# A change to a kernel

A Trainium2 kernel in raw Bass. Each change is traced through the code before it is run; then its result is given, and at the end why.

## The inputs

From the reference program:

~~~python
kernel_name = 'mk_prb_d1_jaxref_r4_e54384'
_drawn_inputs = setup_inputs
def setup_inputs(seed: int=0):
    np.random.seed(seed)
    _w = jnp.asarray
    def _L0_attn_setup():
        import jax, jax.numpy as jnp
        import numpy as np
        NUM_HEADS = 16
        ROPE_BASE = 10000.0
        def _rotate_half(x):
            xr = x.reshape(*x.shape[:-1], -1, 2)
            x1, x2 = (xr[..., 0], xr[..., 1])
            return jnp.stack((-x2, x1), axis=-1).reshape(x.shape)
        def _rope(x):
            hd = x.shape[-1]
            n = x.shape[-2]
            inv_freq = 1.0 / ROPE_BASE ** (jnp.arange(0, hd, 2, dtype=jnp.float32) / hd)
            freqs = jnp.outer(jnp.arange(n, dtype=jnp.float32), inv_freq)
            freqs = jnp.repeat(freqs, 2, axis=-1)
            return x * jnp.cos(freqs) + _rotate_half(x) * jnp.sin(freqs)
        key = jax.random.key(seed)
        k0, k1, k2 = jax.random.split(key, 3)
        B, N, D = (2, 512, 256)
        X = jax.random.normal(k0, (B, N, D), jnp.float32)
        Wqkv = jax.random.normal(k1, (D, 3 * D), jnp.float32) * D ** (-0.5)
        Wout = jax.random.normal(k2, (D, D), jnp.float32) * D ** (-0.5)
        bout = jnp.zeros((D,), jnp.float32)
        return {'X': X, 'Wqkv': Wqkv, 'Wout': Wout, 'bout': bout}
    _L0_attn_in = _L0_attn_setup()
    def _L0_ffn_setup():
        import jax, jax.numpy as jnp
        import numpy as np
        NUM_TRUE = 8
        NUM_NULL = 2
        NUM_EXPERTS = NUM_TRUE + NUM_NULL
        TOP_K = 2
        key = jax.random.key(seed)
        k0, k1, k2 = jax.random.split(key, 3)
        B, S, D = (4, 512, 256)
        inputs = jax.random.normal(k0, (B, S, D), dtype=jnp.float32)
        gate_w = jax.random.normal(k1, (NUM_EXPERTS, D), dtype=jnp.float32) * 0.02
        gate_b = jnp.zeros((NUM_EXPERTS,), dtype=jnp.float32)
        expert_w = jax.random.normal(k2, (NUM_TRUE, D, D), dtype=jnp.float32) * 0.02
        expert_b = jnp.zeros((NUM_TRUE, D), dtype=jnp.float32)
        return {'inputs': inputs, 'gate_w': gate_w, 'gate_b': gate_b, 'expert_w': expert_w, 'expert_b': expert_b}
    _L0_ffn_in = _L0_ffn_setup()
    _d = {'L0_attn_X': _L0_attn_in['X'], 'L0_attn_Wqkv': _L0_attn_in['Wqkv'], 'L0_attn_Wout': _L0_attn_in['Wout'], 'L0_attn_bout': _L0_attn_in['bout'], 'L0_ffn_gate_w': _L0_ffn_in['gate_w'], 'L0_ffn_gate_b': _L0_ffn_in['gate_b'], 'L0_ffn_expert_w': _L0_ffn_in['expert_w'], 'L0_ffn_expert_b': _L0_ffn_in['expert_b']}
    _x0 = _d['L0_attn_X']
    _d['L0_attn_X'] = jax.random.normal(jax.random.fold_in(jax.random.key(seed), 1), (2, 2048, 256), dtype=_x0.dtype)
    del _x0
    return _d
def setup_inputs(seed=0):
    import zlib
    import numpy as np
    out = dict(_drawn_inputs(seed))
    spreads = {'L0_attn_bout': (0.0, 0.1), 'L0_ffn_gate_b': (0.0, 0.1), 'L0_ffn_expert_b': (0.0, 0.1)}
    factors = {}
    for name, (base, spread) in spreads.items():
        noise = np.random.default_rng([zlib.crc32(name.encode()), seed]).standard_normal(out[name].shape)
        drawn = base * np.exp(spread * noise) if base else spread * noise
        out[name] = jnp.asarray(drawn.astype(out[name].dtype))
    for name, factor in factors.items():
        out[name] = (out[name] * factor).astype(out[name].dtype)
    return out
~~~

## The kernel

This version passes the check below. Parts that the changes do not touch are left out, as marked.

~~~python
from contextlib import ExitStack
import numpy as np
import concourse.bass as bass
from concourse import mybir
ALU = mybir.AluOpType
ACT = mybir.ActivationFunctionType
AX = mybir.AxisListType
F32 = mybir.dt.float32
BF16 = mybir.dt.bfloat16
U32 = mybir.dt.uint32
F16 = mybir.dt.float16
P = 128
B, N, D = 2, 2048, 256
HEADS, HD = 16, 16
EXPERTS, GATES = 8, 10
# ... lines 16 to 18 left out
TT = N // P
TILES = B * TT
CH = 512
CT = CH // P
CHUNKS = N // CH
QKT = 2 * D // P
HG = 4
GROUPS = B * HEADS // HG
# ... lines 27 to 29 left out
SIDES = 2
PAIRS = HG // SIDES
ROW0 = P // SIDES
PR = 3 * HD
MR = 2
# ... lines 35 to 38 left out
ONE = 1
# ... lines 40 to 42 left out
def load_heads(engine, qk_s, into, of, parts, chunks, g, done):
    for a in range(SIDES):
        hs = slice(a * PAIRS, (a + 1) * PAIRS)
        for n, p in enumerate(parts):
            for odd in range(2):
                at = a * ROW0 + n * HD + odd * (HD // 2)
                engine.dma_start(into[at:at + HD // 2, chunks, :, :].rearrange("r c q n -> r c (q n)"),
                                 qk_s[of, p, chunks, odd, g, :, hs, :].rearrange("c d q n -> d c (q n)")).then_inc(done, 16)
Q_PARTS, K_PARTS = (0, 0, 1), (0, 1, 0)
LOADS = 3 * SIDES * 2
def project(nc, x, wqk, wvg, we, be, bout, gb, cos, sin, qk_s, v_s, we_s, be_s, xd, ys, acc, xn, escale, idx, unscale, etab, bo,
            hot, ge, eye, later, identf, identh, lane, number, at, Qs, Ks):
    with ExitStack() as ctx:
        sb = lambda n, s, d=F32: ctx.enter_context(nc.sbuf_tensor(n, s, d))
        sems = []
        def sem(n):
            sems.append(ctx.enter_context(nc.semaphore(n)))
            return sems[-1]
        pair = lambda n: [sem(f"{n}{i}") for i in range(2)]
# ... lines 62 to 108 left out
        psT = ctx.enter_context(nc.psum_tensor("psT", [P, 2, CH], F32))
        psQ = ctx.enter_context(nc.psum_tensor("psQ", [P, 2, CH], F32))
        psV = ctx.enter_context(nc.psum_tensor("psV", [P, CT, CH], F32))
        x_in = [ctx.enter_context(nc.semaphore(f"x_in{i}")) for i in range(B * CHUNKS)]
        w2_in = [ctx.enter_context(nc.semaphore(f"w2_in{i}")) for i in range(2)]
        be_in = ctx.enter_context(nc.semaphore("be_in"))
# ... lines 115 to 130 left out
        e_stored = pair("e_stored")
# ... lines 132 to 135 left out
        v_stored = pair("v_stored")
# ... lines 137 to 158 left out
        tables = sem("tables")
# ... lines 160 to 164 left out
        LAST = NB * CHUNKS - 1
        block = ctx.enter_context(nc.Block())
        @block.sync
        def _(sp):
            def load_x(s, into):
                j, b = divmod(s, NB)
                sp.dma_start(acc[:, b * TT + j * CT:b * TT + (j + 1) * CT, :],
# ... lines 172 to 185 left out
            for s in range(4, NB * CHUNKS):
# ... lines 187 to 194 left out
            def stores(s, j, b):
# ... lines 196 to 203 left out
            for j in range(CHUNKS):
                for b in range(NB):
                    e = 2 * j + b
                    sp.wait_ge(xn_ok, ONE + e + 1)
                    sp.dma_start(xd[(b * TT + j * CT) * P:(b * TT + (j + 1) * CT) * P, :].rearrange("(t p) d -> p t d", p=P),
                                 xn[:, b * TT + j * CT:b * TT + (j + 1) * CT, :]).then_inc(spare, 16)
                    stores(e, j, b)
# ... lines 211 to 213 left out
            for b in range(2):
                sp.wait_ge(v_stored[b], ONE + 16 * CHUNKS)
                sp.wait_ge(e_stored[b], ONE + 16 * EXPERTS // 2)
            for k in range(QKT):
                sp.wait_ge(part_stored[k], ONE + 16 * NB * CHUNKS)
# ... lines 219 to 221 left out
            sp.wait_ge(spare, ONE + 16 * (2 + NB * CHUNKS))
        @block.gpsimd
        def _(pool):
# ... lines 225 to 255 left out
            nc.gpsimd.iota(lane[:, :], pattern=[[1, P]], base=0, channel_multiplier=0,
                           allow_small_or_imprecise_dtypes=True).then_inc(tables, 1)
            for i in range(2):
                nc.gpsimd.iota(number[:, i * TT:(i + 1) * TT], pattern=[[P, TT]], base=-i * TT * P, channel_multiplier=1,
                               allow_small_or_imprecise_dtypes=True).then_inc(tables, 1)
# ... lines 261 to 266 left out
            nc.gpsimd.memset(identf[:, :], 0.0).then_inc(pool_b, 1)
            nc.gpsimd.memset(identh[:, :], 0.0).then_inc(pool_b, 1)
            pool.wait_ge(pool_b, ONE + 4)
            for a in range(SIDES):
                rows = slice(a * ROW0, (a + 1) * ROW0)
                for i in range(2):
                    pool.wait_ge(const_b, ONE + 2 * (2 * a + i))
                    nc.gpsimd.affine_select(out=later[rows, i, :], in_=later[rows, i, :], compare_op=ALU.is_ge, fill=LOW,
                                            base=i * ROW0, pattern=[[-1, P]], channel_multiplier=1).then_inc(const_b, 1)
                    pool.wait_ge(const_b, ONE + 2 * (2 * a + i) + 1)
                    nc.gpsimd.affine_select(out=eye[rows, i, :], in_=eye[rows, i, :], compare_op=ALU.not_equal, fill=1.0,
                                            base=i * ROW0, pattern=[[-1, P]], channel_multiplier=1).then_inc(const_b, 1)
            pool.wait_ge(const_b, ONE + 4 * SIDES)
            for unit in (identf, identh):
                nc.gpsimd.affine_select(out=unit[:, :], in_=unit[:, :], compare_op=ALU.not_equal, fill=1.0, base=0,
                                        pattern=[[-1, P]], channel_multiplier=1).then_inc(const_b, 1)
            pool.wait_ge(const_b, ONE + 4 * SIDES + 2)
# ... lines 284 to 301 left out
            for j in range(CHUNKS):
# ... lines 303 to 315 left out
        def _(act):
# ... lines 317 to 323 left out
            def copy_v(s, j, b):
# ... lines 325 to 330 left out
                nc.scalar.activation(lg[:, bass.ds(b * TT + j * CT, CT), :], psV[:, :, D:D + GATES], ACT.Copy,
                                     scale=g_scale).then_inc(lg_ok, 1)
            def normal_x(s, j, b):
                act.wait_ge(less_ok, ONE + s + 1)
                for t in range(CT):
                    tile = j * CT + b * TT + t
                    ins = nc.scalar.activation(xn[:, tile, :], acc[:, tile, :], ACT.Identity, bias=less[b][:, t:t + 1],
# ... lines 338 to 348 left out
            for parts, whole, cols, of in QKV_PARTS:
                nc.scalar.activation(parts[:, 0, :, cols], whole[:, :, cols], ACT.Copy, scale=wscale[:, of:of + 1]
# ... lines 351 to 383 left out
            for j in range(CHUNKS):
                body(j, j == 0, j == CHUNKS - 1)
# ... lines 386 to 391 left out
            load_heads(act, qk_s, Ks[0], 1, K_PARTS, slice(0, CHUNKS), 0, ahead_in)
            load_heads(act, qk_s, Qs[0], 0, Q_PARTS, slice(0, CHUNKS), 0, ahead_in)
        @block.vector
        def _(dve):
            def tile_of(j, b, t):
                return acc[:, bass.ds(j * CT + b * TT + t, 1), :].rearrange("p o d -> p (o d)")
# ... lines 398 to 418 left out
            def scales(at, cols, ps):
                nc.vector.tensor_reduce(wexp[:, cols], ps, AX.X, ALU.max).then_inc(w_step, 1)
                dve.wait_ge(w_step, ONE + at + 1)
                nc.vector.tensor_scalar_max(wexp[:, cols], wexp[:, cols], 1e-28).then_inc(w_step, 1)
                dve.wait_ge(w_step, ONE + at + 2)
                nc.vector.tensor_single_scalar(wexp[:, cols].bitcast(U32), wexp[:, cols].bitcast(U32), 0x7F800000,
                                               ALU.bitwise_and).then_inc(w_step, 1)
                dve.wait_ge(w_step, ONE + at + 3)
                nc.vector.tensor_scalar_mul(unscale[:, cols], wexp[:, cols], 2.0 ** -14 / XSCALE).then_inc(w_step, 1)
                nc.vector.tensor_scalar(wscale[:, cols].bitcast(U32), wexp[:, cols].bitcast(U32), -1.0,
                                        float((2 * 127 + 14) << 23), ALU.mult, ALU.add).then_inc(w_step, 1)
            def max_qkv():
                for whole, cols, of in ((wqk_sb, slice(0, 2 * D), OF_QK), (wvg_sb, slice(0, D), OF_V),
                                        (wvg_sb, slice(D, D + GATES), OF_G)):
                    ins = nc.vector.tensor_reduce(wmax[:, of:of + 1], whole[:, :, cols], AX.XY, ALU.max,
# ... lines 434 to 438 left out
            def scale_qkv():
# ... lines 440 to 443 left out
                for n, (parts, whole, cols, of) in enumerate(QKV_PARTS):
                    dve.wait_ge(wh_ok, ONE + n + 1)
                    nc.vector.scalar_tensor_tensor(out=parts[:, 1, :, cols], in0=whole[:, :, cols],
                                                   scalar=wscale[:, of:of + 1], in1=parts[:, 0, :, cols],
# ... lines 448 to 514 left out
            for j in range(CHUNKS):
                body(j, j == 0, j == CHUNKS - 1)
# ... lines 517 to 566 left out
            ahead = psV[:, 0, 0:TILES * EXPERTS].rearrange("p (t e) -> p t e", e=EXPERTS)
            dve.wait_ge(exp_ok, ONE + 1)
            step(nc.vector.tensor_tensor(lg[:, :, true], ahead, row(first[:, 0, :], EXPERTS), ALU.add))
# ... lines 570 to 583 left out
            step(nc.vector.tensor_copy(at[:, :, :], cut[:, :, :]))
# ... lines 585 to 591 left out
        def _(pe):
            def transposes(s, j, b):
                pe.wait_ge(xn_ok, ONE + s + 1)
                pe.wait_ge(xl_ok, ONE + KC * s)
                for k in range(KC):
                    for t in range(CT):
                        ins = pe.transpose(psT[:, k, t * P:(t + 1) * P], xn[:, j * CT + b * TT + t, k * P:(k + 1) * P],
# ... lines 599 to 605 left out
            def values(s, b):
                pe.wait_ge(lg_ok, ONE + s)
                for t in range(CT):
                    rows = slice(t * P, (t + 1) * P)
                    product(psV[:, t, 0:D + GATES], lambda x, w, k: xp[b][:, x, k, rows], lambda x, w, k: wvp[:, w, k, :]
                            ).then_inc(vg_ps, 1)
            def queries(s, b, q):
                pe.wait_ge(rope_ok[(q + 2) % QKT], ONE + s + q // 2)
                cols = slice(q * P, (q + 1) * P)
                product(psQ[:, q % 2, :], lambda x, w, k: wqp[:, w, k, cols], lambda x, w, k: xp[b][:, x, k, :]
# ... lines 616 to 639 left out
            for j in range(CHUNKS):
                body(j, j == CHUNKS - 1)
# ... lines 642 to 656 left out
def attend(nc, qk_s, v_s, we_s, be_s, xd, ys, wout, escale, idx, unscale, etab, Qs, Ks, Vs, xn, acc, hot, ge, eye, later, identf,
           identh, wo, on, wsel, bo, second, lane, number, at):
    with ExitStack() as ctx:
        sb = lambda n, s, d=F32: ctx.enter_context(nc.sbuf_tensor(n, s, d))
        sems = []
        def sem(n):
            sems.append(ctx.enter_context(nc.semaphore(n)))
            return sems[-1]
        pair = lambda n: [sem(f"{n}{i}") for i in range(2)]
        each = lambda n, m: [[sem(f"{n}{i}{c}") for c in range(m)] for i in range(2)]
        NPR = 4
# ... lines 668 to 679 left out
        minus = flat[:, 13 * CH:14 * CH].bitcast(F16).rearrange("p (q n) -> p q n", q=PAIRS)
        joined = [flat[:, (14 + i) * CH:(15 + i) * CH].bitcast(BF16).rearrange("p (a n) -> p a n", a=SIDES) for i in range(2)]
        probs = [sb(f"probs{i}", [P, HG, CH]) for i in range(NPR)]
        ones = sb("ones", [P, CH], F16)
        MQ = HG * CT
        KB = CHUNKS
        blk = sb("blk", [P, CHUNKS * MQ, KB])
        nm = sb("nm", [P, SIDES, MQ // SIDES])
# ... lines 688 to 698 left out
        SB = 3
        psS = ctx.enter_context(nc.psum_tensor("psS", [P, SB, CH], F32))
        psP = ctx.enter_context(nc.psum_tensor("psP", [P, 2, 2 * CH], F32))
        psO = ctx.enter_context(nc.psum_tensor("psO", [P, CH], F32))
        q_in = each("q_in", 2)
        k_in = each("k_in", 2)
        v_in = pair("v_in")
        m_in = each("m_in", CHUNKS)
        blank = ctx.enter_context(nc.semaphore("blank"))
        one_rows = sem("one_rows")
        s_ps = sem("s_ps")
        s_read = [sem(f"s_read{i}") for i in range(SB)]
# ... lines 711 to 714 left out
        HALVES = SIDES
        item_ps = pair("item_ps")
        item_ok = pair("item_ok")
# ... lines 718 to 720 left out
        lists_ok = sem("lists_ok")
        ids_step = sem("ids_step")
        ids_ok = sem("ids_ok")
        x_got = [ctx.enter_context(nc.semaphore(f"x_got{i}")) for i in range(2)]
        x_high = sem("x_high")
        x_split = sem("x_split")
        e_in = pair("e_in")
        y_stored = pair("y_stored")
        y_in = [ctx.enter_context(nc.semaphore(f"y_in{i}")) for i in range(2)]
        gate_step_b = sem("gate_step_b")
        bout_ok = sem("bout_ok")
# ... lines 732 to 740 stand in the diff
            whole = [(i / (CT * c - 1), i) for i in range(CT * c)]
            return [kt for _, kt in sorted(whole + [((d + 0.1) / CT, CT * c + d) for d in range(CT)])]
        units = [(c, kt) for c in WALK for kt in tiles(c)]
        NU = len(units)
        diag = [kt - CT * c if kt >= CT * c else None for c, kt in units]
        q0s = [0 if d is None else d * P for d in diag]
        ends = [u for u in range(NU) if u == NU - 1 or units[u + 1][0] != units[u][0]]
        HEAD = [i % SIDES * PAIRS + i // SIDES for i in range(HG)]
        PV0 = ONE + NPR
        DG = sum(d is not None for d in diag)
        MLOADS = 16 * SIDES
        def of_chunk(ahead, c):
            head, full = [], []
            for qt in range(c * CT, c * CT + CT):
                w = (qt % CT + 1) * P
                if 2 * w <= CH:
                    head.append(("q", ahead, qt, 0, PAIRS, c, w, True))
                else:
                    head += [("q", ahead, qt, p, 1, c, w, True) for p in range(PAIRS)]
                full += [("q", ahead, qt, p, 1, kc, CH, False) for kc in range(c) for p in range(PAIRS)]
# ... lines 761 to 763 left out
        def with_m(chunks, carried):
            seq = []
            for ahead, c in chunks:
                its = of_chunk(ahead, c)
# ... lines 768 to 770 left out
                carried = (ahead, c)
            return seq
        first_order = with_m([(1, 3), (1, 0)], None)
        JOINED = CHUNKS - 1
        joins = [x for x in first_order if x[0] == "q" and not x[7] and x[5] == 0]
        first_items = [x for x in first_order if not (x[0] == "q" and not x[7] and x[5] == 1)]
        NF = len(first_items)
        EG = MTILES_USED // 2 // 4
        PE_ORDER = {
# ... lines 780 to 790 left out
            "behind": (
# ... lines 792 to 803 left out
        def order_of(kind):
# ... lines 805 to 808 left out
            order, ns, nv, half, pairs = [], SB, 0, None, dict(x=0, y=0, r=0)
# ... lines 810 to 827 left out
            assert not queue and not outs and nv == NU and ns == NU * HG + (SB if more else 0)
            assert kind != "experts" or pairs == dict(x=EG, y=EG, r=0)
            return order
        KINDS = ("plain", "route", "experts", "behind", "last")
        orders = {kind: order_of(kind) for kind in KINDS}
        KIND = ["plain", "route"] + ["experts"] * 4 + ["behind", "last"]
        def is_item(order, at):
            x = order[at]
            return x[0] in "mor" or x[0] == "q" and any(y[:-1] == x[:-1] for y in order[:at])
        lists = {kind: [x for at, x in enumerate(orders[kind]) if is_item(orders[kind], at)] for kind in KINDS}
        NI = {kind: len(lists[kind]) for kind in KINDS}
        assert all(NI[kind] % 2 == 0 for kind in ("plain", "route", "experts", "behind"))
# ... lines 840 to 844 left out
        for i in range(SB):
            NTH["s", 0, 0, i] = len(NTH)
        for g in range(GROUPS):
            for x in orders[KIND[g]]:
                if x[0] == "s":
                    NTH[("s", g) + x[1:] if x[1] < NU else ("s", g + 1, 0, x[2])] = len(NTH)
                elif x[0] in "xy":
                    NTH[x[0], EG * (g - 2) + x[1]] = len(NTH)
        def wait_read(engine, k):
            engine.wait_ge(s_read[k % SB], ONE + k // SB + 1)
        BEFORE = [sum(NI[kind] // 2 for kind in KIND[:g]) for g in range(GROUPS)]
        def uses(g, n):
            return BEFORE[g] + (NF + n) // 2
        def pair_of(g, i):
            return (EG * (g - 2) + i) % 2, (EG * (g - 2) + i) // 2
# ... lines 860 to 866 stand in the diff
            HC = CHUNKS // 2
            def load_q(g, r, half):
                load_heads(sp, qk_s, Qs[r], 0, Q_PARTS, slice(half * HC, (half + 1) * HC), g, q_in[r][half])
            def load_k(g, r, half):
                load_heads(sp, qk_s, Ks[r], 1, K_PARTS, slice(half * HC, (half + 1) * HC), g, k_in[r][half])
            def load_v(g, r, half):
                ts = slice(half * HC * CT, (half + 1) * HC * CT)
                w = g % (HEADS // HG) * HG * VW
                sp.dma_start(Vs[r][:, ts, :], v_s[g // (HEADS // HG), :, ts, w:w + HG * VW]).then_inc(v_in[r], 16)
            def load(g, r, half):
# ... lines 877 to 879 left out
            def store_m(slot, count, turn, r, c):
                sp.wait_ge(item_ok[slot], ONE + count + 1)
                for a in range(SIDES):
                    sp.dma_start(Qs[r][a * ROW0 + PR:a * ROW0 + PR + MR, c, :, :].rearrange("r q n -> r (q n)"),
                                 nmT[turn % 2][a * MROWS // SIDES:(a + 1) * MROWS // SIDES, :]).then_inc(m_in[r][c], 16)
# ... lines 885 to 895 left out
            for r in range(2):
                for a in range(SIDES):
                    sp.dma_start(Ks[r][a * ROW0 + PR:a * ROW0 + PR + MR, :, :, :].rearrange("r c q n -> r (c q) n"),
                                 ones[0:MR, :].unsqueeze(1).to_broadcast([MR, CHUNKS * PAIRS, CH])
# ... lines 900 to 902 left out
            n = first_items.index(("m", 1, 3))
# ... lines 904 to 907 left out
            for g in range(GROUPS):
# ... lines 909 to 911 left out
                for at, x in enumerate(order):
# ... lines 913 to 921 left out
                    elif x[0] == "pv" and x[1] in ends and units[x[1]][0] in FREED and g < GROUPS - 2:
                        u = x[1]
                        sp.wait_ge(pv_ok, PV0 + NU * g + u + 1)
# ... lines 925 to 931 left out
                    n += is_item(order, at)
            sp.wait_ge(wo_in, ONE + 16)
        @block.gpsimd
        def _(pool):
            for every in sems:
                pool.sem_inc(every, PV0 if every is pv_ok else ONE)
            def mask(g, u):
                for h in range(HG):
                    wait_read(pool, NTH["s", g, u, h])
                v = probs[u % NPR][:, :, q0s[u]:q0s[u] + P]
# ... lines 942 to 951 left out
            def tables(n):
                nc.gpsimd.tensor_scalar(at_row[:, n, :], lane[:, :], at[:, 1, n:n + 1], None, ALU.is_equal
                                        ).then_inc(lists_ok, 1)
                t = n % TILES
                nc.gpsimd.tensor_scalar(at_tile[:, n, :], lane[:, 0:MTILES], at[:, 0, n:n + 1], number[:, t:t + 1],
                                        ALU.is_equal, ALU.mult).then_inc(lists_ok, 1)
# ... lines 958 to 961 left out
                                                 ).then_inc(x_got[n % 2], 16)
            def split(n):
                pool.wait_ge(x_got[n % 2], 16 * 2 * (n // 2 + 1))
                if n >= 2:
                    pool.wait_ge(s_ps, ONE + NTH["x", n - 2] + 1)
                rows = xt[n % 2].rearrange("p t d -> p (t d)")
                nc.gpsimd.tensor_copy(xs[n % 2][:, 0, :], rows).then_inc(x_high, 1)
                pool.wait_ge(x_high, ONE + n + 1)
                nc.gpsimd.tensor_tensor(xs[n % 2][:, 1, :], rows, xs[n % 2][:, 0, :], ALU.subtract).then_inc(x_split, 1)
                if n + 2 < MTILES_USED // 2:
# ... lines 972 to 978 stand in the diff
                    split(0)
                for x in [("s", 0, i) for i in range(SB)] + orders[KIND[g]]:
                    if x[0] == "s" and x[2] == HG - 1 and x[1] < NU:
                        u = x[1]
                        if diag[u] is not None:
# ... lines 984 to 990 stand in the diff
                        if g == 1 and u == ends[1]:
                            pool.wait_ge(ids_ok, ONE + 1)
                            for i in range(2):
                                nc.gpsimd.memset(bt[i], 0.0).then_inc(bt_ok, 1)
                            for n in range(2):
                                fetch(n)
                        if (g, u) in fetched:
                            passed(g, u)
                            if fetched[g, u] == (0, 0):
                                for i in range(2):
                                    pool.wait_ge(y_stored[i], ONE + 16 * EG * 2)
                                    pool.wait_ge(e_in[i], ONE + 16 * LOADS_E * EG * 2)
                            elif fetched[g, u] == (0, 1):
                                pool.wait_ge(pv_ok, PV0 + NU * g)
# ... lines 1005 to 1010 left out
        def _(act):
            exp_scale = act.alloc_register("exp_scale")
            act.reg_load(exp_scale, escale[0:1, 0:1].bitcast(U32))
            def body(g):
                    order = orders[KIND[g]]
                    def copy_out(n):
                        act.wait_ge(pv_ok, PV0 + NU * g + ends[n] + 1)
                        act.wait_ge(r_ok, ONE + max(CHUNKS * g + n - 1, 0))
                        nc.scalar.copy(ot[n % 2][:, :], psO[:, :]).then_inc(o_copied, 1)
                    def probabilities(u, i):
                        h, k, q0 = HEAD[i], NTH["s", g, u, i], q0s[u]
                        if i == 0:
                            act.wait_ge(pv_ok, PV0 + NU * g + u + 1 - NPR)
                        act.wait_ge(s_ps, ONE + k + 1)
                        nc.scalar.activation(probs[u % NPR][:, h, q0:CH], psS[:, k % SB, q0:CH], ACT.Exp,
                                             scale=exp_scale).then_inc(s_read[k % SB], 1)
                        if i == HG - 1 and u - COPY_LAG in ends:
                            copy_out(ends.index(u - COPY_LAG))
                        if i == HG - 1 and u == NU - 1:
                            copy_out(CHUNKS - 1)
                    for i in range(SB):
                        probabilities(0, i)
                    for x in order:
                        if x[0] == "s" and x[1] < NU:
                            probabilities(x[1], x[2])
                        elif x[0] in "xy":
                            k = NTH[x[0], EG * (g - 2) + x[1]]
                            buf, before = pair_of(g, x[1])
                            act.wait_ge(s_ps, ONE + k + 1)
                            if x[0] == "x":
                                nc.scalar.copy(xT[buf].rearrange("p w n -> p (w n)"), psS[:, k % SB, :].bitcast(F16)
                                               ).then_inc(s_read[k % SB], 1)
                            else:
                                act.wait_ge(y_stored[buf], ONE + 16 * before)
                                nc.scalar.copy(yt[buf], psS[:, k % SB, :]).then_inc(s_read[k % SB], 1)
            for a in range(SIDES):
# ... lines 1047 to 1057 stand in the diff
                body(g)
        @block.vector
        def _(dve):
            MS = 3
            def parts(turn, c, waits):
                at = MS * turn
                for slot, count in waits:
                    dve.wait_ge(item_ok[slot], ONE + count + 1)
                halves = nmp[:, 0:MROWS].rearrange("p (a i m) -> p a i m", a=SIDES, i=MR)
                nc.vector.tensor_reduce(nm[:, :, :].rearrange("p a m -> p (a m)"), blk[:, c * MQ:(c + 1) * MQ, :], AX.X,
                                        ALU.max, negate=True).then_inc(m_step, 1)
                dve.wait_ge(m_step, ONE + at + 1)
                nc.vector.tensor_scalar_mul(halves[:, :, 0, :], nm[:, :, :], MSCALE).then_inc(m_step, 1)
                dve.wait_ge(m_step, ONE + at + 2)
                nc.vector.scalar_tensor_tensor(out=halves[:, :, 1, :], in0=nm[:, :, :], scalar=MSCALE,
                                               in1=halves[:, :, 0, :], op0=ALU.mult, op1=ALU.subtract
                                               ).then_inc(m_step, 1)
            def reduce(item, slot):
                qt, p, np_, kc, w = item[2:7]
                row = qt // CT * MQ + p * CT + qt % CT
                if np_ == 1:
                    out = blk[:, row:row + MQ // SIDES + 1:MQ // SIDES, kc]
                    src = psP[:, slot, :].rearrange("p (a n) -> p a n", a=SIDES)[:, :, 0:w]
                else:
                    out = blk[:, row:row + (HG - 1) * CT + 1:CT, kc]
                    src = psP[:, slot, :].rearrange("p (a q n) -> p (a q) n", a=SIDES, q=PAIRS)[:, :, 0:w]
# ... lines 1084 to 1090 stand in the diff
                                                         in1=apart(n)[:, a, :], scale=1.0, scalar=LOW, op0=ALU.add,
                                                         op1=ALU.max, accum_out=blk[:, row, 0:1])
                ins.then_inc(item_ok[slot], 1)
            def turned(slot, turn):
                nc.vector.tensor_copy(nmT[turn % 2][:, :], psP[0:MROWS, slot, :].bitcast(F16)[:, 0:P]).then_inc(item_ok[slot], 1)
            def normalise(j, r, n, c, slot):
                at = CHUNKS * (2 * j + r) + n
                t = psP[:, slot, 0:CH].rearrange("p (t h w) -> p t h w", t=CT, h=HG)
                nc.vector.reciprocal(rs[:, n % 2, :, :], t[:, :, :, HD]).then_inc(r_ok, 1)
                dve.wait_ge(r_ok, ONE + at + 1)
                dst = on[:, bass.ds(j, 1), c * CT:(c + 1) * CT, r * GR:(r + 1) * GR].rearrange("p o t (h w) -> p (o t) h w", h=HG)
                nc.vector.tensor_tensor(dst, t[:, :, :, 0:HD],
                                        rs[:, n % 2, :, :].unsqueeze(3).to_broadcast([P, CT, HG, HD]), ALU.mult
                                        ).then_inc(item_ok[slot], 1)
# ... lines 1105 to 1110 left out
            for n, item in enumerate(first_items):
                dve.wait_ge(item_ps[n % 2], ONE + HALVES * (n // 2 + 1))
                if item[0] == "m":
                    turned(n % 2, 0)
                    continue
                if item in joins:
                    reduce_joined(item, n % 2, joins.index(item))
                else:
                    reduce(item, n % 2)
                c = item[2] // CT
                if not any(x[0] == "q" and x[2] // CT == c for x in first_items[n + 1:]):
                    parts((3, 0).index(c), c, [(k % 2, k // 2) for k in (n - 1, n)])
            def list_rows(i, slot, count):
                ps = psP[:, slot, 0:MTILES]
                if i == 0:
                    nc.vector.tensor_copy(listed, ps).then_inc(item_ok[slot], 1)
                    dve.wait_ge(item_ok[slot], ONE + count + 1)
                    dve.sem_inc(carrier, 1)
                    return
                nc.vector.tensor_tensor(listed, ps, listed, ALU.add).then_inc(item_ok[slot], 1)
                dve.wait_ge(item_ok[slot], ONE + count + 1)
# ... lines 1132 to 1170 left out
            def add_first():
                dve.wait_ge(y_in[0], 16 * TILES)
                dve.wait_ge(bout_ok, ONE + TILES)
                for t in range(TILES):
                    nc.vector.scalar_tensor_tensor(out=acc[:, t, :], in0=xn[:, t, :], scalar=wsel[:, 0, t:t + 1],
                                                   in1=acc[:, t, :], op0=ALU.mult, op1=ALU.add).then_inc(added, 1)
            for g in range(GROUPS):
# ... lines 1178 to 1181 left out
                for n, item in enumerate(items):
                    slot = slot_of(n)
                    dve.wait_ge(item_ps[slot], ONE + HALVES * (uses(g, n) + 1))
                    if item[0] == "r":
                        list_rows(item[1], slot, uses(g, n))
                    elif item[0] == "q":
                        reduce(item, slot)
                        key = (item[1], item[2] // CT)
# ... lines 1190 to 1193 left out
                    elif item[0] == "m":
                        ahead, c = item[1:]
# ... lines 1196 to 1203 left out
                        turned(slot, M_TURN[item[1:]])
                    else:
                        normalise(j, r, WALK.index(item[2]), item[2], slot)
# ... lines 1207 to 1210 left out
        def _(pe):
            def sides(rows):
                return [slice(a * ROW0, a * ROW0 + rows) for a in range(SIDES)]
            def scores_q(item, a, slot, r):
                qt, p0, np_, kc, w, last = item[2:8]
                t, rows, all_rows = qt % CT, slice(a * ROW0, a * ROW0 + PR), slice(a * ROW0, (a + 1) * ROW0)
                for p in range(p0, p0 + np_):
                    at = a * CH + (p - p0) * (CH // np_)
                    ins = pe.matmul(psP[:, slot, at:at + w], Qs[r][rows, qt // CT, p, t * P:(t + 1) * P],
                                    Ks[r][rows, kc, p, 0:w], start=True, stop=True)
                    for i in range(2 if last else 0):
                        ins = pe.matmul(psP[:, slot, at + w - P:at + w], eye[all_rows, i, :], later[all_rows, i, :],
                                        start=False, stop=True, skip_group_check=True)
                ins.then_inc(item_ps[slot], 1)
            def turn_m(slot, turn):
                pe.wait_ge(m_step, ONE + 3 * (turn + 1))
                pe.sem_inc(carrier, 1)
                pe.transpose(psP[:, slot, :].bitcast(F16)[:, 0:P], nmp[:, :], identh[:, :]
                             ).then_inc(item_ps[slot], HALVES)
            def arrived(count, r, of_q, of_k):
                count -= r == 0
                for half in of_q:
                    pe.wait_ge(q_in[r][half], ONE + 16 * LOADS * count)
                for half in of_k:
                    pe.wait_ge(k_in[r][half], ONE + 16 * LOADS * count)
# ... lines 1236 to 1250 stand in the diff
                    turn_m(n % 2, 0)
# ... lines 1252 to 1259 stand in the diff
                rows = slice(a * ROW0, a * ROW0 + PR + MR)
                if i == 0 and kt == 0:
                    pe.wait_ge(m_in[r][c], ONE + MLOADS * (j + 1))
                pe.wait_ge(s_read[k % SB], ONE + k // SB)
# ... lines 1264 to 1270 stand in the diff
                buf, _ = pair_of(g, x[1])
                n = NTH["x", EG * (g - 2) + x[1]]
                pe.wait_ge(s_read[n % SB], ONE + n // SB)
                pe.wait_ge(x_split, ONE + EG * (g - 2) + x[1] + 1)
                pe.sem_inc(carrier, 1)
                for w in range(2):
                    for k in range(KC):
                        for t in range(2):
                            at_k = w * CH + (2 * k + t) * P
                            ins = pe.transpose(psS[:, n % SB, :].bitcast(F16)[:, at_k:at_k + P],
                                               xs[buf][:, w, t * D + k * P:t * D + (k + 1) * P], identh[:, :])
                ins.then_inc(s_ps, 1)
            def list_rows(i, slot):
                pe.wait_ge(lists_ok, ONE + 2 * TILES * (i + 1))
                for t in range(TILES):
                    ins = pe.matmul(psP[:, slot, 0:MTILES], at_row[:, i * TILES + t, :], at_tile[:, i * TILES + t, :],
                                    start=(t == 0), stop=(t == TILES - 1))
                ins.then_inc(item_ps[slot], HALVES)
            def expert(buf, bank):
                todo = [(w0, w1, k) for w0, w1 in ((0, 0), (0, 1), (1, 0)) for k in range(KC)]
                for t in range(2):
                    for n, (w0, w1, k) in enumerate(todo):
                        at_k, of = (2 * k + t) * P, (KC * w1 + k) * D
                        pe.matmul(psS[:, bank, t * D:(t + 1) * D], xT[buf][:, w0, at_k:at_k + P],
                                  wt[2 * buf + t][:, of:of + D], start=(n == 0), stop=False)
# ... lines 1296 to 1301 stand in the diff
                    def pv(u):
                        c, kt = units[u]
                        q0, end = q0s[u], u in ends
                        if diag[u] is None:
                            for h in range(HG):
                                wait_read(pe, NTH["s", g, u, h])
                        else:
                            pe.wait_ge(masked, ONE + DG * g + sum(d is not None for d in diag[:u]) + 1)
                        if kt == 0:
                            pe.wait_ge(o_copied, ONE + CHUNKS * g + WALK.index(c))
                        for h in range(HG):
                            ins = pe.matmul(psO[h * VW:(h + 1) * VW, q0:CH], Vs[r][:, kt, h * VW:(h + 1) * VW],
                                            probs[u % NPR][:, h, q0:CH], start=(kt == 0), stop=end,
                                            tile_position=(0, h * VW))
                        ins.then_inc(pv_ok, 1)
                    pe.wait_ge(v_in[r], ONE + 16 * 2 * (j + 1))
                    n, here = 0, False
                    for at, x in enumerate(order):
                        if x[0] == "s":
                            if x[1] < NU:
                                scores(g, j, r, x[1], x[2])
                            else:
                                scores(g + 1, j + r, 1 - r, 0, x[2])
# ... lines 1325 to 1330 stand in the diff
                            continue
                        if x[0] == "y":
                            of_x, of_y = NTH["x", EG * (g - 2) + x[1]], NTH["y", EG * (g - 2) + x[1]]
                            buf, before = pair_of(g, x[1])
                            wait_read(pe, of_x)
                            pe.wait_ge(e_in[buf], ONE + 16 * LOADS_E * (before + 1))
                            pe.wait_ge(ones_ok, ONE + 1)
                            pe.wait_ge(s_read[of_y % SB], ONE + of_y // SB)
                            expert(buf, of_y % SB)
                            continue
                        slot = slot_of(n)
# ... lines 1342 to 1344 left out
                        pe.wait_ge(item_ok[slot], ONE + uses(g, n))
                        if x[0] == "q":
                            scores_q(x, x[-1], slot, r ^ x[1])
                        elif x[0] == "m":
                            turn_m(slot, 4 * g + M_TURN[x[1:]])
                        elif x[0] == "r":
                            list_rows(x[1], slot)
                        else:
                            pe.wait_ge(o_copied, ONE + CHUNKS * g + WALK.index(x[2]) + 1)
                            for t in range(CT):
                                ins = pe.transpose(psP[:, slot, t * P:(t + 1) * P], ot[WALK.index(x[2]) % 2][:, t * P:(t + 1) * P],
                                                   identf[:, :])
                            ins.then_inc(item_ps[slot], HALVES)
# ... lines 1358 to 1363 stand in the diff
        aT = [ctx.enter_context(nc.sbuf_tensor(f"aT{i}", [P, KC, P], F32)) for i in range(2)]
        psT = ctx.enter_context(nc.psum_tensor("psT_c", [P, 4, CH], F32))
        ps = ctx.enter_context(nc.psum_tensor("ps", [P, 4, CH], F32))
        t_ps = sem("t_ps")
        t_ok = sem("t_ok")
        o_ps = sem("o_ps")
        o_add = sem("o_add")
        o_out = sem("o_out")
        y_add = sem("y_add")
# ... lines 1373 to 1383 stand in the diff
                if t >= 4:
                    pe.wait_ge(t_ok, t - 3)
                for k in range(KC):
                    ins = pe.transpose(psT[:, t % 4, k * P:(k + 1) * P], on[:, t // TT * KC + k, t % TT, :], ident[:, :])
                ins.then_inc(t_ps, 1)
            turn(0)
            for t in range(TILES):
                if t + 1 < TILES:
                    turn(t + 1)
                pe.wait_ge(t_ok, t + 1)
                if t >= 4:
                    pe.wait_ge(o_add, t - 3)
# ... lines 1396 to 1406 left out
        def _(dve):
            for t in range(TILES):
                nc.vector.scalar_tensor_tensor(out=acc[:, t, :], in0=second(t), scalar=wsel[:, 1, t:t + 1],
                                               in1=acc[:, t, :], op0=ALU.mult, op1=ALU.add).then_inc(y_add, 1)
                dve.wait_ge(o_ps, t + 1)
                dve.wait_ge(y_add, t + 1)
                nc.vector.tensor_tensor(acc[:, t, :], ps[:, t % 4, 0:D], acc[:, t, :], ALU.add).then_inc(o_add, 1)
def build(nc, x, wqk, wvg, wout, bout, gb, we, be, cos, sin, out):
    qk_s = nc.dram_tensor("qk_scratch", [2, NP, CHUNKS, 2, GROUPS, HD // 2, HG, CH], F16, kind="Internal").ap()
    v_s = nc.dram_tensor("v_scratch", [B, P, TT, HEADS * VW], F32, kind="Internal").ap()
# ... lines 1417 to 1420 left out
    with ExitStack() as ctx:
        sb = lambda n, s, d=F32: ctx.enter_context(nc.sbuf_tensor(n, s, d))
        acc = sb("acc", [P, TILES, D])
# ... lines 1424 to 1434 left out
        Qs = [sb("Qs0", [P, CHUNKS, PAIRS, CH], F16)]
        Ks = [sb("Ks0", [P, CHUNKS, PAIRS, CH], F16)]
        number = sb("number", [P, TILES])
        at = sb("at", [P, 2, 2 * TILES])
        identf = sb("identf", [P, P])
        identh = sb("identh", [P, P], F16)
        project(nc, x, wqk, wvg, we, be, bout, gb, cos, sin, qk_s, v_s, we_s, be_s, xd, ys, acc, xn, escale, idx, unscale, etab,
                bo, hot, ge, eye, later, identf, identh, lane, number, at, Qs, Ks)
        Qs.append(sb("Qs1", [P, CHUNKS, PAIRS, CH], F16))
        Ks.append(sb("Ks1", [P, CHUNKS, PAIRS, CH], F16))
        Vs = [sb(f"Vs{i}", [P, TT, HG * VW]) for i in range(2)]
        on = sb("on", [P, B * KC, TT, P])
# ... lines 1447 to 1449 left out
        def second(t):
            if t >= 24:
                return rest[:, t - 24, :]
            place = (Qs[0][:, :, :, :].rearrange("p c a n -> p (c a n)").bitcast(F32),
                     Ks[0][:, :, :, :].rearrange("p c a n -> p (c a n)").bitcast(F32),
                     Vs[0][:, :, :].rearrange("p t w -> p (t w)"))[t // 8]
            return place[:, t % 8 * D:(t % 8 + 1) * D]
        attend(nc, qk_s, v_s, we_s, be_s, xd, ys, wout, escale, idx, unscale, etab, Qs, Ks, Vs, xn, acc, hot, ge, eye, later, identf,
               identh, wo, on, wsel, bo, second, lane, number, at)
        output(nc, wo, identf, acc, on, wsel, second, out)
# ... lines 1460 to 1490 left out
~~~

## The check

Each version is built for the chip and then run in the instruction-level simulator with its race detector on. The run must end, and the outputs must be finite and agree with the reference within bounds. A version can fail by a data race, a semaphore race, a deadlock, NaN or inf, wrong values, a read of memory that it has not written, or a refusal by the build. The simulator fills memory that was never written with NaN and refuses most reads of bytes that still belong to an earlier tile. The race detector takes semaphore waits and drains, with what follows from them, as order. Queue order serves between TensorE's matmuls and transposes, except in the row-tile case below; on another engine it does not order a compute instruction's write after an earlier compute instruction's read, whatever the distance. It also counts as data races, when nothing orders them, two engines on one PSUM bank and 32-partition quadrant, reads included; two matmuls from different row tiles of one tiling mode into one bank and quadrant; and two Pool instructions in which different Q7 cores both read or both write the same 16 partitions, the cores being counted from each operand's start partition. A wait on an engine's compute instruction covers its earlier compute instructions. Most reads of SBUF or PSUM bytes last written under another tensor's name are refused, padding included.

## Change 1, to the kernel above

~~~diff
--- before.py
+++ after.py
@@ -732,9 +732,9 @@
         bt_ok = sem("bt_ok")
         ones_ok = sem("ones_ok")
         added = sem("added")
-        minus_ok = sem("minus_ok")
-        apart_ps = sem("apart_ps")
-        apart_ok = sem("apart_ok")
+        minus_ok = ctx.enter_context(nc.semaphore("minus_ok"))
+        apart_ps = [ctx.enter_context(nc.semaphore(f"apart_ps{i}")) for i in range(2)]
+        apart_ok = ctx.enter_context(nc.semaphore("apart_ok"))
         WALK = (3, 2, 0, 1)
         FREED = {2: 1, 1: 0}
         def tiles(c):
@@ -860,7 +860,9 @@
         LOADS_E = 4
         SPOTS = [u for u in range(NU) if units[u][0] >= 2 or units[u][0] == 1 and u < ends[3] - 1]
         def apart(n):
-            return probs[NPR - 1][:, n % 2 * SIDES:(n % 2 + 1) * SIDES, :]
+            return probs[n // 2][:, n % 2 * SIDES:(n % 2 + 1) * SIDES, :]
+        def apart_bank(n, a):
+            return psS[:, a, :] if n % 2 == 0 else (psS[:, SIDES, :], psO[:, :])[a]
         block = ctx.enter_context(nc.Block())
         @block.sync
         def _(sp):
@@ -972,7 +974,9 @@
                     pool.wait_ge(x_split, ONE + n + 1)
                     fetch(n + 2)
             fetched = {(6 + i, SPOTS[t + 2]): (t, i) for i in range(2) for t in range(TILES)}
-            for n in range(TILES):
+            FRONT = 26
+            behind = iter(range(FRONT, 2 * TILES))
+            for n in range(FRONT):
                 tables(n)
             for g in range(GROUPS):
                 if g == 2:
@@ -984,7 +988,8 @@
                             mask(g, u)
                         if g == 0 and u in SPOTS[:TILES]:
                             passed(g, u)
-                            tables(TILES + SPOTS.index(u))
+                            for n in range(2 if 10 <= SPOTS.index(u) < 10 + TILES - FRONT else 1):
+                                tables(next(behind))
                         if g in (3, 4) and u in SPOTS[:TT]:
                             t = (g - 3) * TT + SPOTS.index(u)
                             nc.gpsimd.tensor_tensor(acc[:, t, :], acc[:, t, :], bo[:, :], ALU.add).then_inc(bout_ok, 1)
@@ -1047,11 +1052,12 @@
                 rows = slice(a * ROW0, a * ROW0 + PR)
                 nc.scalar.activation(minus[rows, :, :], Qs[0][rows, JOINED, :, :], ACT.Copy, scale=-1.0).then_inc(minus_ok, 1)
             for n in range(len(joins)):
-                act.wait_ge(apart_ps, ONE + HALVES * (n + 1))
-                if n >= 2:
-                    at = first_items.index(joins[n - 2])
-                    act.wait_ge(item_ok[at % 2], ONE + at // 2 + 1)
-                nc.scalar.activation(apart(n), psS[:, 0:SIDES, :], ACT.Relu).then_inc(apart_ok, 1)
+                act.wait_ge(apart_ps[n % 2], HALVES * (n // 2 + 1))
+                if n % 2 == 0:
+                    nc.scalar.activation(apart(n), psS[:, 0:SIDES, :], ACT.Relu).then_inc(apart_ok, SIDES)
+                else:
+                    for a in range(SIDES):
+                        nc.scalar.activation(apart(n)[:, a, :], apart_bank(n, a), ACT.Relu).then_inc(apart_ok, 1)
             for at in (first_items.index(x) for x in joins[-2:]):
                 act.wait_ge(item_ok[at % 2], ONE + at // 2 + 1)
             for g in range(GROUPS):
@@ -1084,7 +1090,7 @@
                 nc.vector.tensor_reduce(out, src, AX.X, ALU.max).then_inc(item_ok[slot], 1)
             def reduce_joined(item, slot, n):
                 qt, p = item[2], item[3]
-                dve.wait_ge(apart_ok, ONE + n + 1)
+                dve.wait_ge(apart_ok, SIDES * (n + 1))
                 for a in range(SIDES):
                     row = qt // CT * MQ + (a * PAIRS + p) * CT + qt % CT
                     ins = nc.vector.tensor_tensor_reduce(out=joined[slot][:, a, :], in0=psP[:, slot, a * CH:(a + 1) * CH],
@@ -1236,15 +1242,16 @@
             def scores_apart(item, n):
                 qt, p = item[2], item[3]
                 cols = slice(qt % CT * P, (qt % CT + 1) * P)
-                pe.wait_ge(minus_ok, ONE + SIDES)
-                pe.wait_ge(apart_ok, ONE + n)
+                pe.wait_ge(minus_ok, SIDES)
+                if n >= 2:
+                    pe.wait_ge(apart_ok, SIDES * (n - 1))
                 for a in range(SIDES):
                     rows = slice(a * ROW0, a * ROW0 + PR)
-                    pe.matmul(psS[:, a, :], Qs[0][rows, JOINED, p, cols], Ks[0][rows, 1, p, :], start=True, stop=False)
+                    pe.matmul(apart_bank(n, a), Qs[0][rows, JOINED, p, cols], Ks[0][rows, 1, p, :], start=True, stop=False)
                 for a in range(SIDES):
                     rows = slice(a * ROW0, a * ROW0 + PR)
-                    pe.matmul(psS[:, a, :], minus[rows, p, cols], Ks[0][rows, 0, p, :], start=False, stop=True
-                              ).then_inc(apart_ps, 1)
+                    pe.matmul(apart_bank(n, a), minus[rows, p, cols], Ks[0][rows, 0, p, :], start=False, stop=True
+                              ).then_inc(apart_ps[n % 2], 1)
             for n, item in enumerate(first_items):
                 pe.wait_ge(item_ok[n % 2], ONE + n // 2)
                 if item[0] == "m":
@@ -1252,8 +1259,9 @@
                     continue
                 for a in range(SIDES):
                     scores_q(item, a, n % 2, 0)
-                if item in joins:
-                    scores_apart(item, joins.index(item))
+                ahead = n - 2 if n in (2, 3) else joins.index(item) + 2 if item in joins else len(joins)
+                if ahead < len(joins):
+                    scores_apart(joins[ahead], ahead)
             def scores(g, j, r, u, i):
                 k, q0 = NTH["s", g, u, i], q0s[u]
                 (c, kt), a, p = units[u], i % SIDES, i // SIDES
@@ -1264,7 +1272,7 @@
                 pe.matmul(psS[:, k % SB, q0:CH], Ks[r][rows, kt // CT, p, kt % CT * P:(kt % CT + 1) * P],
                           Qs[r][rows, c, p, q0:CH], start=True, stop=True).then_inc(s_ps, 1)
             pe.wait_ge(one_rows, ONE + 16 * 2 * SIDES)
-            pe.wait_ge(apart_ok, ONE + len(joins))
+            pe.wait_ge(apart_ok, SIDES * len(joins))
             for i in range(SB):
                 scores(0, 0, 0, 0, i)
             def turn_x(g, x):
@@ -1296,6 +1304,9 @@
                     ins = pe.matmul(psS[:, bank, t * D:(t + 1) * D], one3[:, :], bt[buf][:, t * D // 2:(t + 1) * D // 2].bitcast(BF16),
                                     start=False, stop=True)
                 ins.then_inc(s_ps, 1)
+            def idle_products(n):
+                for i in range(n):
+                    pe.transpose(psS[:, i % SB, 0:P], identf[:, :], identf[:, :])
             def body(g):
                     j, r = divmod(g, 2)
                     order = orders[KIND[g]]
@@ -1325,6 +1336,8 @@
                             continue
                         if x[0] == "pv":
                             pv(x[1])
+                            if (g, x[1]) == (GROUPS - 1, NU - 1):
+                                idle_products(7)
                             continue
                         if x[0] == "x":
                             turn_x(g, x)
@@ -1358,6 +1371,7 @@
                         n += is_item(order, at)
             for g in range(GROUPS):
                 body(g)
+            idle_products(14)
 def output(nc, wo, ident, acc, on, wsel, second, out):
     with ExitStack() as ctx:
         sem = lambda n: ctx.enter_context(nc.semaphore(n))
@@ -1373,11 +1387,12 @@
         block = ctx.enter_context(nc.Block())
         @block.sync
         def _(sp):
-            for c in range(TILES // CT):
-                sp.wait_ge(o_add, CT * (c + 1))
-                sp.dma_start(out[c // CHUNKS, c % CHUNKS * CH:(c % CHUNKS + 1) * CH, :]
-                             .rearrange("(t p) d -> p t d", p=P), acc[:, c * CT:(c + 1) * CT, :]).then_inc(o_out, 16)
-            sp.wait_ge(o_out, 16 * TILES // CT)
+            stores = [(c * CT, CT) for c in range(TILES // CT - 1)] + [(TILES - CT + t, 1) for t in range(CT)]
+            for t, n in stores:
+                sp.wait_ge(o_add, t + n)
+                sp.dma_start(out[t // TT, t % TT * P:(t % TT + n) * P, :].rearrange("(t p) d -> p t d", p=P),
+                             acc[:, t:t + n, :]).then_inc(o_out, 16)
+            sp.wait_ge(o_out, 16 * len(stores))
         @block.tensor
         def _(pe):
             def turn(t):
~~~

### Trace

1. Hunks, in order.
 - Semaphores: `minus_ok`, `apart_ps` (now two), `apart_ok` leave `sems`, so the Pool's ONE increment no longer reaches them.
 - `apart(n)` moves from `probs[3]` to `probs[n // 2]`. The new `apart_bank` names psS banks 0, 1 for even n, and psS bank 2 and psO for odd n.
 - Pool: 26 tables in front, the rest through the iterator `behind`.
 - ACT: new waits, Relu split for odd n, the `item_ok` wait of join n-2 removed.
 - DVE: the `apart_ok` threshold changes.
 - PE: `scores_apart` thresholds and banks, issue two joins ahead, the final `apart_ok` wait.
 - PE: `idle_products(7)` after the last pv, `idle_products(14)` at the end, both into psS.
 - Output: 11 stores in place of 8, `o_out` total.

2. Counts without ONE. `minus_ok` gets one increment per side, 2 in all, and PE waits for `SIDES` = 2. `apart_ok` gets 2 per n: one increment of SIDES for even n, two of 1 for odd n. DVE waits for 2*(n+1), and PE at the end for 2*8 = 16. `apart_ps[n%2]` gets 2 per n, and ACT waits for 2*(n//2+1): n=0 needs 2 on [0], n=1 needs 2 on [1], n=6 needs 8 on [0], n=7 needs 8 on [1]. Every visible user was changed. Raw semaphores counted from 0 already stand beside these (`x_got`, `y_in`).

3. How many joins? `of_chunk(1, 3)` gives full items for qt 12..15, kc 0..2, p 0..1. Those with kc == 0 number 8; chunk 0 has no full items. So n runs 0..7 and n//2 runs 0..3, inside NPR = 4. `n % 2 * SIDES` picks half 0:2 or 2:4 of HG = 4. Each join owns its own [P, 2, 512] F32 block.

4. Is every apart product issued once, and in order? n = 2 issues 0 and n = 3 issues 1; join k issues k+2 for k = 0..5; joins 6 and 7 give 8 and 9, which `ahead < len(joins)` drops. This needs join 0 at item 4 or later. The head of chunk 3 has one item for qt 12 (2*128 <= 512), one for 13 (2*256 <= 512), two each for 14 and 15: 6 items. With the head first, joins stand at 6, 7, 10, 11, 14, 15, 18, 19. The lines that join head and full are left out, so this placement is not proven. The names and the loop fit it.

5. Deadlock question. PE at join k waits for `item_ok` of item n-2, then for `apart_ok >= 2*(k+1)`, which is ACT finishing apart k. ACT needs only `apart_ps` of k, issued two joins earlier. For k = 0, item 6: apart 0 was issued at item 2 and ACT reads it without waiting for DVE. DVE at join k waits for item_ps (already issued) and apart k. PE at item 2 waits for `minus_ok`, whose increments come from ACT before its join loop. No cycle appears.

6. Bank reuse. Apart n writes the banks of n-2. PE waits for `SIDES * (n - 1)`; after ACT finishes n-2 the count is exactly 2*(n-1). For n = 2 that is 2, after the two-bank Relu of n = 0; for n = 3 it is 4, after both Relus of n = 1; for n = 7 it is 12. While ACT reads banks 0 and 1, PE may write bank 2 and psO, which are separate banks. Each bank always takes the same row tile: a=0 for banks 0 and 2, a=1 for bank 1 and psO. Could n+1's row tile 0 raise the count that ACT awaits for n's row tile 1? The parity split of `apart_ps` prevents it.

7. Accumulation. Both groups of one n are open together but in different banks. The PSUM page of the Trainium skill says that a start clears bits over its own bank and quadrants only, so the second start leaves the first group alone. The result is Q·K1 − Q·K0 in all 512 columns; Relu plus psP's S0 gives the maximum, as before.

8. Removed ACT wait: what did it order? First, the overwrite of `probs[3]` under DVE's read; no block is reused now. Second, by transitivity, DVE's rewrite of `joined[slot]`. For item n, DVE waits for `item_ps[slot]`, which PE raised after `pe.wait_ge(item_ok[n % 2], ONE + n // 2)`, that is, after DVE's item n-2. Earlier writes to that slot are therefore complete, and the order survives.

9. Real use of probs and psO afterwards. ACT waits for `item_ok` of `joins[-2:]` before `body(0)`; DVE runs in order, so its reads of all eight blocks are over before the first Exp writes probs[0]. PE waits for `apart_ok` 16 before `scores(0, 0, 0, 0, i)`, so banks 0..2 and psO have been read by then. The first pv into psO has kt = 0, q0 = 0, `start=True`, covering all columns under the same name. Pool masks follow `wait_read`.

10. Earlier reads of operands. Apart 0 at item 2 reads Ks[0] chunks 0 and 1 and Qs[0] chunk 3, rows 0..47 and 64..111. These were loaded in `project`; item 0 reads the same loads. SP's ones rows and `store_m` touch rows 48..49 and 112..113, outside `PR` = 48.

11. Pool tables. TILES = 32, so `behind` holds 26..63: 38 tables. NU = 16+12+4+8 = 40, ends = 15, 27, 31, 39; SPOTS has 28 + 6 = 34 entries. `SPOTS[:32]` gives 32 visits, with two tables for index 10..15: 32 + 6 = 38, exactly used up. Is any table written earlier than before, perhaps over live bytes? Index 0..9 write 26..35, index 10 writes 36 and 37 (before: 42), index 13 writes 42 and 43, index 15 writes 46 and 47, index 16 writes 48 as before. None is earlier. PE's `list_rows` waits for ONE + 64 and ONE + 128; two increments per table in rising order give these, all within group 0.

12. `idle_products(7)`. It writes psS banks 0..2 after pv of unit 39 in group 7. That unit is kt 3 of chunk 1, key 1.0, not diagonal, so pv runs `wait_read` for its four scores. Four successive k cover all three banks at their last counts, since the assert leaves no further "s" and "last" has no x or y. ACT's reads are done. Inputs are the F32 identity, the output is F32 [P, 128], same row tile each time. Nobody reads psS later.

13. `idle_products(14)` follows on the same queue. Output's `psT_c` may use those banks; its PE writes come later in queue order, and readers wait for `t_ps`, raised after them.

14. Output stores: (0,4)..(24,4), then 28, 29, 30, 31 with n = 1. Waits are `o_add` 4..28, then 29..32. For t = 31: out[1, 1920:2048], acc[:, 31:32]. The total is 16*11 = 176, matching 11 DMAs.

15. Weighing. The riskiest new access is psO and psS bank 2 as a second product buffer with the DVE wait gone; `pe.wait_ge(apart_ok, SIDES * (n - 1))` and the final wait for 16 close it, and separate probs blocks close the SBUF side. What remains is the unseen item order (step 4) and one extra semaphore. The forecast is that the version passes.

Verdict before the run: it passes the check (chance of passing: 88 in 100).

### Result

The version passed the check. It also gave the right result on a Trainium2 chip.

## Why change 1 passed

A near version failed with a semaphore race:

~~~text
SemaphoreRace: PE (I-10516) waits for semaphore $230 apart_ok >= 3, which can be met by Pool (I-3929) (incremented it to 1), Activation (I-5588) (incremented it to 3) and also by Activation (I-5588) (incremented it to 3), Activation (I-5590) (incremented it to 4), Activation (I-5591) (incremented it to 5): on hardware the wait may pass after either.
~~~

From that version to this one:

~~~diff
--- before.py
+++ after.py
@@ -733,7 +733,7 @@
         ones_ok = sem("ones_ok")
         added = sem("added")
-        minus_ok = sem("minus_ok")
-        apart_ps = pair("apart_ps")
-        apart_ok = sem("apart_ok")
+        minus_ok = ctx.enter_context(nc.semaphore("minus_ok"))
+        apart_ps = [ctx.enter_context(nc.semaphore(f"apart_ps{i}")) for i in range(2)]
+        apart_ok = ctx.enter_context(nc.semaphore("apart_ok"))
         WALK = (3, 2, 0, 1)
         FREED = {2: 1, 1: 0}
@@ -1053,5 +1053,5 @@
                 nc.scalar.activation(minus[rows, :, :], Qs[0][rows, JOINED, :, :], ACT.Copy, scale=-1.0).then_inc(minus_ok, 1)
             for n in range(len(joins)):
-                act.wait_ge(apart_ps[n % 2], ONE + HALVES * (n // 2 + 1))
+                act.wait_ge(apart_ps[n % 2], HALVES * (n // 2 + 1))
                 if n % 2 == 0:
                     nc.scalar.activation(apart(n), psS[:, 0:SIDES, :], ACT.Relu).then_inc(apart_ok, SIDES)
@@ -1091,5 +1091,5 @@
             def reduce_joined(item, slot, n):
                 qt, p = item[2], item[3]
-                dve.wait_ge(apart_ok, ONE + SIDES * (n + 1))
+                dve.wait_ge(apart_ok, SIDES * (n + 1))
                 for a in range(SIDES):
                     row = qt // CT * MQ + (a * PAIRS + p) * CT + qt % CT
@@ -1243,7 +1243,7 @@
                 qt, p = item[2], item[3]
                 cols = slice(qt % CT * P, (qt % CT + 1) * P)
-                pe.wait_ge(minus_ok, ONE + SIDES)
+                pe.wait_ge(minus_ok, SIDES)
                 if n >= 2:
-                    pe.wait_ge(apart_ok, ONE + SIDES * (n - 1))
+                    pe.wait_ge(apart_ok, SIDES * (n - 1))
                 for a in range(SIDES):
                     rows = slice(a * ROW0, a * ROW0 + PR)
@@ -1273,5 +1273,5 @@
                           Qs[r][rows, c, p, q0:CH], start=True, stop=True).then_inc(s_ps, 1)
             pe.wait_ge(one_rows, ONE + 16 * 2 * SIDES)
-            pe.wait_ge(apart_ok, ONE + SIDES * len(joins))
+            pe.wait_ge(apart_ok, SIDES * len(joins))
             for i in range(SB):
                 scores(0, 0, 0, 0, i)
~~~

The place most easily broken is the count on `apart_ok`. In the near version it came from `sem(...)`, so `pool.sem_inc(every, ...)` added ONE to it while ACT added its own increments. The kernel before the change ordered the two: PE ran `pe.wait_ge(apart_ok, ONE + n)` even for n = 0, so the Pool's increment came before any apart product and before ACT's Relu.

With `if n >= 2`, joins 0 and 1 go out with no such wait. ACT can then add 2 (n = 0), 1 and 1 (n = 1) while the Pool's 1 is still missing. PE's first wait, `ONE + SIDES * (n - 1)` = 3 at n = 2, is meant to be 1 + 2. Without the Pool's 1, it is met by 2 + 1, one increment into n = 1. That is the message's `apart_ok >= 3`, with Pool I-3929 and Activation I-5588, I-5590 and I-5591; the last two are likely the two Relus of n = 1.

Here `apart_ok = ctx.enter_context(nc.semaphore("apart_ok"))` keeps it out of `sems`. ACT alone raises it, and `pe.wait_ge(apart_ok, SIDES * (n - 1))` = 2 is met by n = 0's Relu only. The rule, that one wait must not be reachable by different increments, comes from the check and the message.

The trace in hindsight. The forecast was right. Steps 2 and 6 decided it: ACT alone raises the semaphore, and the thresholds recount as 2 for n = 2, 4 for n = 3, 12 for n = 7 and 16 at the end. Step 2 settles the counts without ONE but does not state what the base would have cost: the start-up increment had lost its order once joins 0 and 1 stopped waiting. Step 4 rested on left-out lines for the item order, with joins from item 6; the pass leaves no ordering fault there. The trace also counts 38 tables in `behind`, 40 units, 34 entries in `SPOTS`, 11 stores and 176. The result also settles the doubt over one extra semaphore.

To carry over. When a change drops the first waits on a semaphore that another engine raises to a base at start, check whether anything still orders that base increment before the producer's increments; if nothing does, a later threshold can be met by different sums, unless the increments it does not count are ordered after the wait.
